# A change to a kernel

A Trainium2 kernel in raw Bass for eight cores. Each change is traced through the code before it is run; then its result is given, and at the end why.

## The inputs

From the reference program:

~~~python
kernel_name = 'mk_macaron_d1_jaxref_2048_62271c'
def setup_inputs(seed: int = 0):
    np.random.seed(seed)
    _w = jnp.asarray
    def _L0_attn_setup():
        import jax, jax.numpy as jnp
        import numpy as np
        B, T, D, H = (2, 2048, 2048, 16)
        HS = D // H
        key = jax.random.key(seed)
        ks = jax.random.split(key, 5)
        s = 0.02
        return {'x': jax.random.normal(ks[0], (B, T, D), dtype=jnp.float32), 'wq': jax.random.normal(ks[1], (D, D), dtype=jnp.float32) * s, 'wk': jax.random.normal(ks[2], (D, D), dtype=jnp.float32) * s, 'wv': jax.random.normal(ks[3], (D, D), dtype=jnp.float32) * s, 'wo': jax.random.normal(ks[4], (D, D), dtype=jnp.float32) * s}
    _L0_attn_in = _L0_attn_setup()
    def _L0_ffn_setup():
        import jax, jax.numpy as jnp
        import numpy as np
        Q_MAX = 127.0
        def _ste_round(x):
            return x + jax.lax.stop_gradient(jnp.round(x) - x)
        key = jax.random.key(seed)
        k1, k2 = jax.random.split(key)
        B, S, D_IN, D_OUT = (4, 4096, 2048, 2048)
        x = jax.random.normal(k1, (B, S, D_IN), dtype=jnp.float32)
        weight = jax.random.normal(k2, (D_OUT, D_IN), dtype=jnp.float32) / np.sqrt(D_IN)
        return {'x': x, 'weight': weight}
    _L0_ffn_in = _L0_ffn_setup()
    _d = {
        "L0_attn_x": _L0_attn_in["x"],
        "L0_attn_wq": _L0_attn_in["wq"],
        "L0_attn_wk": _L0_attn_in["wk"],
        "L0_attn_wv": _L0_attn_in["wv"],
        "L0_attn_wo": _L0_attn_in["wo"],
        "L0_ffn_weight": _L0_ffn_in["weight"],
    }
    _x0 = _d["L0_attn_x"]
    _d["L0_attn_x"] = jax.random.normal(jax.random.fold_in(jax.random.key(seed), 1), (4, 4096, 2048), dtype=_x0.dtype)
    del _x0
    return _d
~~~

## The kernel

This version passes the check below. Parts that the changes do not touch are left out, as marked.

~~~python
import numpy as np
import concourse.bass as bass
import concourse.mybir as mybir
from concourse.bass_utils import run_bass_kernel_spmd
from contextlib import ExitStack
F32 = mybir.dt.float32
BF16 = mybir.dt.bfloat16
I32 = mybir.dt.int32
AF = mybir.ActivationFunctionType
ALU = mybir.AluOpType
AX = mybir.AxisListType
D = 2048
T = 4096
NT = 32
NIC = 16
H = 16
NHG = H // 2
OWN = 16
EPS = 1e-5
SH = 256.5
WMEAN_INV = 1.0 / (D * D)
def own_tiles(j):
    return [t for t in range(NT) if (0 if (t % 4) in (0, 3) else 1) == j]
MAGIC = 12582912.0
UNITS = [u for t5 in range(8) for u in
         [("k", 0, t5), ("k", 1, t5)] + ([("q", 0, t5), ("q", 1, t5)] if t5 < 4 else [])
         + [("v", tc, t5) for tc in range(4)]]
NU = len(UNITS)
UIDX = {u: n for n, u in enumerate(UNITS)}
NORMED = [n for n, u in enumerate(UNITS) if u[0] != "v"]
NN = len(NORMED)
STEPS = [(qg, dc, side, k) for qg in range(4) for dc in range(2) for side in range(2) for k in range(4 * qg + 4)]
NS = len(STEPS)
FIRST = [s for s in range(NS) if s == 0 or STEPS[s][:2] != STEPS[s - 1][:2]]
NG = len(FIRST)
MASKS = [sum(STEPS[r][3] >= 4 * STEPS[r][0] for r in range(s)) for s in range(NS + 1)]
O_END = [4 * (t + 1) + 4 * max(0, t - 2) for t in range(OWN)]
F_END = [4 * min(t + 3, OWN) + 4 * (t + 1) for t in range(OWN)]
def unit_ends():
    ends, n = [], 0
    for u in range(NU):
        n += 8 if UNITS[u][0] == "v" else 16
        ends.append(n)
        n += u - 2 in NORMED
    return ends, n
UNIT_END, N_FILL = unit_ends()
GROUP_FILL = 8
def filled(s):
    g = sum(f <= s for f in FIRST)
    return GROUP_FILL * g + (N_FILL - GROUP_FILL * NG) * (s + 1) // NS
DONE_AT = [min(s for s in range(NS) if filled(s) >= UNIT_END[u]) for u in range(NU)]
def build():
    nc = bass.Bass("TRN2", target_bir_lowering=False)
    x0 = nc.dram_tensor("x0", [T, D], F32, kind="ExternalInput").ap()
    wqT = nc.dram_tensor("wqT", [D, D], F32, kind="ExternalInput").ap()
    wkT = nc.dram_tensor("wkT", [D, D], F32, kind="ExternalInput").ap()
    wvT = nc.dram_tensor("wvT", [D, D], F32, kind="ExternalInput").ap()
    woT = nc.dram_tensor("woT", [D, D], F32, kind="ExternalInput").ap()
    wfT = nc.dram_tensor("wfT", [D, D], F32, kind="ExternalInput").ap()
    ident_in = nc.dram_tensor("ident_in", [128, 128], F32, kind="ExternalInput").ap()
    maskd_in = nc.dram_tensor("maskd_in", [128, 128], F32, kind="ExternalInput").ap()
    msel_in = nc.dram_tensor("msel_in", [128, OWN], F32, kind="ExternalInput").ap()
    schs_in = nc.dram_tensor("schs_in", [128, 1], F32, kind="ExternalInput").ap()
    y_out = nc.dram_tensor("y_out", [OWN, 128, D], F32, kind="ExternalOutput").ap()
    s_y1own = nc.dram_tensor("s_y1own", [OWN, 128, D], F32, kind="Internal").ap()
    s_ylT = nc.dram_tensor("s_ylT", [NT, 128, NIC * 128], BF16, kind="Internal").ap()
    s_attn = nc.dram_tensor("s_attn", [OWN, 128, D], BF16, kind="Internal").ap()
    s_wq = nc.dram_tensor("s_wq", [NIC, 128, D], BF16, kind="Internal").ap()
    with ExitStack() as ctx:
        def sem(name):
            return ctx.enter_context(nc.semaphore(name))
        def sb(name, shape, dt=F32):
            return ctx.enter_context(nc.sbuf_tensor(name, shape, dt))
        def vec(name):
            return sb(name, [128, 1])
# ... lines 76 to 81 left out
        l_y1st = [sem("l_y1st0"), sem("l_y1st1")]
# ... lines 83 to 86 left out
        l_wo = sem("l_wo")
        l_wq = sem("l_wq")
# ... lines 89 to 102 left out
        v_ev = sem("v_ev")
# ... lines 104 to 128 left out
        p_u = sem("p_u")
        p_nrm = sem("p_nrm")
# ... lines 131 to 159 left out
        a0 = (nc.sbuf_base + 63) // 64 * 64
        def at(name, kb, shape, dt=F32):
            return nc.alloc_sbuf_tensor_at(name, shape, dt, offset=a0 + int(kb * 1024))
        wq = at("wq", 0, [128, NIC, D], BF16)
# ... lines 164 to 174 left out
        def x_of(t):
            return xfirst[t] if t < 3 else xbuf[t % 5]
        def xqT_of(t):
            return xqTb[2] if t == 2 else xqTb[t % 2]
# ... lines 179 to 181 left out
        wsl = [{n: at(f"w{n}_sl{i}", kb + 8 * j, [128, NIC, 256], BF16) for j, n in enumerate("kvq")}
               for i, kb in enumerate((164, 41))]
        ylstr = [at(f"ylstr{i}", kb, [128, 4, NIC, 128], BF16) for i, kb in enumerate((188, 65, 81))]
        attn_sb = at("attn_sb", 138, [128, OWN, 256], BF16)
        Pt = [at(f"Pt{i}", 146 + i, [128, 512], BF16) for i in range(4)]
        chsc = [at(f"chsc{i}", 162 + i, [128, 512], BF16) for i in range(2)]
        u2 = at("u2", 0, [128, NIC, D], BF16)
        wq2 = [at("wq2a", 64, [128, NIC // 2, D], BF16), at("wq2b", 152, [128, NIC // 2, D], BF16)]
        ybuf = [at(f"ybuf{i}", kb, [128, D]) for i, kb in enumerate((184, 192, 96, 104, 112))]
        xmC = at("xmC", 120, [128, D])
        xq2b = [at(f"xq2b{i}", 128 + 4 * i, [128, D], BF16) for i in range(2)]
        xq2T = [at(f"xq2T{i}", 136 + 4 * i, [128, NIC, 128], BF16) for i in range(2)]
        atb = [at(f"atb{i}", kb, [128, NIC, 128], BF16) for i, kb in enumerate((200, 144))]
        ps = ctx.enter_context(nc.psum_tensor("ps", [128, 4096], F32))
        def bank(i, n=512):
            return ps[:, i * 512:i * 512 + n]
        Sps = [bank(0), bank(1), bank(2)]
        obank = ps[:, 3 * 512:5 * 512].rearrange("p (b f) -> p b f", b=2)[:, :, 0:258].rearrange(
# ... lines 200 to 204 left out
        def _(y):
            def load_x(t):
                if t == 3:
                    y.wait_ge(v_wq, 12)
                if t >= 8:
                    y.wait_ge(v_y1, 4 * (t - 5) + 4)
                y.dma_start(x_of(t)[:, :], x0[t * 128:(t + 1) * 128, :]).then_inc(l_x[t % 5], 16)
            def trans_x(t):
                y.wait_ge(a_xq, t + 1)
                if t >= 3:
                    y.wait_ge(p_ffn, 4 * max(t - 2, 1) + 4)
                y.dma_start_transpose(out=xqT_of(t)[:, :, :], in_=xqb[t % 2][:, :]).then_inc(l_trx[t % 2], 16)
            def trans_y(t):
                b = t % 2
                y.wait_ge(a_yln, t + 1)
                if t >= 2:
                    y.wait_ge(l_ylT[b], 16 * (t // 2))
                y.dma_start_transpose(out=ylnT[b][:, :, :], in_=y1ln[b][:, :]).then_inc(l_tr[b], 16)
            def load_stream(m):
                t5 = m % 8
                if m < 8:
                    y.wait_ge(l_ylT[0], 16 * (2 * t5 + 2))
                    y.wait_ge(l_ylT[1], 16 * (2 * t5 + 2))
                if m == 1:
                    y.wait_ge(p_ffn, 4 * NT)
                    y.wait_ge(v_y1, 4 * NT)
                    y.wait_ge(l_wqst, 128)
                if m >= 3:
                    y.wait_ge(p_u, NU * ((m - 3) // 8) + UIDX[("v", 3, (m - 3) % 8)] + 1)
                y.dma_start(ylstr[m % 3].ap().rearrange("p q c n -> p q (c n)"),
                            s_ylT[4 * t5:4 * t5 + 4, :, :].rearrange("q p f -> p q f")).then_inc(l_str[m % 3], 16)
            for n in range(NIC):
                y.dma_start(stage[n][:, :], wfT[n * 128:(n + 1) * 128, :]).then_inc(l_st[n], 16)
# ... lines 238 to 243 left out
            for t in range(2, NT):
# ... lines 245 to 251 left out
                if t >= 17 and t < 25:
                    c = slice((t - 17) * 2, (t - 17) * 2 + 2)
                    if t == 17:
                        y.wait_ge(v_wq, NIC)
                    y.dma_start(s_wq[c, :, :].rearrange("c p f -> p c f"), wq[:, c, :]).then_inc(l_wqst, 16)
                if t == 26:
                    load_stream(0)
            load_stream(1)
            trans_y(NT - 1)
            def store_attn(hg, qg):
                y.wait_ge(v_att, NG * hg + 2 * qg + 2)
                y.dma_start(s_attn[4 * qg:4 * qg + 4, :, hg * 256:(hg + 1) * 256].rearrange("t p d -> p t d"),
                            attn_sb[:, 4 * qg:4 * qg + 4, :]).then_inc(l_atst[qg], 16)
            def load_at(t):
                y.wait_ge(l_atst[t // 4], 16 * NHG)
                if t == 1:
                    for qg in range(4):
                        y.wait_ge(l_atst[qg], 16 * NHG)
                    y.wait_ge(p_pv, NS * NHG)
                if t >= 2:
                    y.wait_ge(p_c, O_END[t - 2])
                y.dma_start_transpose(out=atb[t % 2][:, :, :], in_=s_attn[t, :, :]).then_inc(l_at[t % 2], 16)
            def load_y(t):
                if t == 2:
                    y.wait_ge(p_pv, NS * NHG)
                if t >= 5:
                    y.wait_ge(l_out[t % 5], 16 * (t // 5))
                y.dma_start(ybuf[t % 5][:, :], s_y1own[t, :, :]).then_inc(l_y[t % 5], 16)
            def trans_xq(t):
                y.wait_ge(a_xq3, t + 1)
                if t >= 2:
                    y.wait_ge(p_c, F_END[t - 2])
                y.dma_start_transpose(out=xq2T[t % 2][:, :, :], in_=xq2b[t % 2][:, :]).then_inc(l_tr2[t % 2], 16)
            def store_out(t):
                y.wait_ge(v_c, F_END[t])
                y.dma_start(y_out[t, :, :], ybuf[t % 5][:, :]).then_inc(l_out[t % 5], 16)
            for m in range(2, 11):
                load_stream(m)
            for hg in range(NHG):
                m0 = 8 * (hg + 1)
                store_attn(hg, 0)
                if hg < NHG - 1:
                    load_stream(m0 + 3)
                    store_attn(hg, 1)
                    load_stream(m0 + 4)
                    load_stream(m0 + 5)
                    store_attn(hg, 2)
                    for m in range(m0 + 6, m0 + 11):
                        if m < 8 * NHG:
                            load_stream(m)
                    store_attn(hg, 3)
                if hg == NHG - 2:
                    y.wait_ge(p_u, NU * NHG)
                    y.wait_ge(p_nrm, NN * NHG)
                    for half in range(2):
                        y.dma_start(wq2[half][:, :, :], s_wq[half * 8:half * 8 + 8, :, :].rearrange("c p f -> p c f")
                                    ).then_inc(l_wq, 16)
                    y.wait_ge(l_y1st[0], 16 * (OWN // 2))
                    y.wait_ge(l_y1st[1], 16 * (OWN // 2))
                    load_y(0)
                    load_y(1)
            store_attn(NHG - 1, 1)
            load_at(0)
            store_attn(NHG - 1, 2)
            store_attn(NHG - 1, 3)
            load_y(2)
            load_at(1)
            for t in range(OWN):
# ... lines 320 to 331 left out
        def _(g):
            g.dma_start(identb[:, :], ident_in[:, :]).then_inc(l_const, 16)
            g.dma_start(maskd[:, :], maskd_in[:, :]).then_inc(l_const, 16)
            g.dma_start(msel[:, :], msel_in[:, :]).then_inc(l_const, 16)
            g.dma_start(st_schs[:, :], schs_in[:, :]).then_inc(l_const, 16)
            def store_y1(t):
                if t < OWN:
                    g.wait_ge(v_y1, 4 * t + 4)
                    g.dma_start(s_y1own[t, :, :], y1b[t % 2][:, :]).then_inc(l_y1st[t % 2], 16)
                g.wait_ge(l_tr[t % 2], 16 * (t // 2 + 1))
                g.dma_start(s_ylT[t, :, :], ylnT[t % 2].ap().rearrange("p c n -> p (c n)")).then_inc(l_ylT[t % 2], 16)
            for t in range(3):
                store_y1(t)
            for hg in range(NHG):
                st = hg % 2
                if hg == 1:
                    for t in range(3, NT):
                        store_y1(t)
                    g.wait_ge(p_ffn, 4 * NT)
                    g.wait_ge(v_y1, 4 * NT)
                    g.wait_ge(l_wqst, 128)
                if hg >= 2:
                    g.wait_ge(p_u, NU * (hg - 1))
                c0 = hg * 256
                for n, src in (("k", wkT), ("v", wvT), ("q", wqT)):
                    g.dma_start(wsl[st][n][:, :, :], src.rearrange("(c p) o -> p c o", p=128)[:, :, c0:c0 + 256]
                                ).then_inc(l_w[st], 16)
            g.wait_ge(p_u, NU * NHG)
            g.wait_ge(p_pv, NS * (NHG - 1))
            g.dma_start(u2[:, :, :], woT.rearrange("(c p) o -> p c o", p=128)).then_inc(l_wo, 16)
        @blk.tensor
        def _(e):
            e.wait_ge(l_const, 64)
            def ffn_chunk(t, oc):
                n = 4 * t + oc
                if oc == 0:
                    e.wait_ge(l_trx[t % 2], 16 * (t // 2 + 1))
                if n >= 8:
                    e.wait_ge(v_y1, n - 7)
                for ic in range(NIC):
                    mm = e.matmul(bank(n % 8), xqT_of(t)[:, ic, :], wq[:, ic, oc * 512:(oc + 1) * 512],
                                  start=(ic == 0), stop=(ic == NIC - 1))
                mm.then_inc(p_ffn, 1)
            e.wait_ge(v_init, 5)
            e.wait_ge(v_wsum, 1)
            e.matmul(bank(5, 1), ones_f[:, :], st_mx[:, :], start=True, stop=True).then_inc(p_wsum, 1)
            e.wait_ge(l_trx[0], 16)
            e.wait_ge(l_trx[1], 16)
            for ic in range(NIC):
                e.wait_ge(v_wq, ic + 1)
                for n in range(8):
                    mm = e.matmul(bank(n), xqT_of(n // 4)[:, ic, :], wq[:, ic, n % 4 * 512:(n % 4 + 1) * 512],
                                  start=(ic == 0), stop=(ic == NIC - 1))
                    if ic == NIC - 1:
                        mm.then_inc(p_ffn, 1)
            for t in range(2, NT):
                for oc in range(4):
                    ffn_chunk(t, oc)
            def projections(hg):
                st = hg % 2
                e.wait_ge(l_w[st], 48 * (hg // 2 + 1))
                for u, (kind, j, t5) in enumerate(UNITS):
                    n = NU * hg + u
                    m = 8 * hg + t5
                    if kind == "k" and j == 0:
                        e.wait_ge(l_str[m % 3], 16 * (m // 3 + 1))
                    if n >= 2:
                        e.wait_ge(v_ev, n - 1)
                    else:
                        e.wait_ge(v_y1, 4 * NT - 1 + n)
                    for ic in range(NIC):
                        if kind == "v":
                            mm = e.matmul(pbank[n % 2][:, 0:256], ylstr[m % 3][:, j, ic, :], wsl[st]["v"][:, ic, :],
                                          start=(ic == 0), stop=(ic == NIC - 1))
                        else:
                            mm = e.matmul(pbank[n % 2], wsl[st][kind][:, ic, j * 128:(j + 1) * 128],
                                          ylstr[m % 3][:, :, ic, :], start=(ic == 0), stop=(ic == NIC - 1))
                        if ic == NIC - 1:
                            mm.then_inc(p_u, 1)
                        if kind != "v" or ic % 2 == 1:
                            yield
                    if u - 2 in NORMED:
                        q = NN * hg + NORMED.index(u - 2)
                        e.wait_ge(a_nsq, q + 1)
                        if q == 0:
                            e.wait_ge(v_y1, 4 * NT)
                        else:
                            e.wait_ge(v_nmax, q)
                        e.matmul(nbank, ones_b[:, :], chsc[q % 2][:, :], start=True, stop=True).then_inc(p_nrm, 1)
                        yield
            def scores(g):
                hg, s = g // NS, g % NS
                qg, dc, side, k = STEPS[s]
                off = max(0, k - 4 * qg) * 128
                kcol = (16 * side + k) * 128
                e.wait_ge(v_ev, NU * hg + 1 + max(UIDX[("q", dc, qg)], UIDX[("k", dc, 4 * side + k // 4)]))
                if g >= 3:
                    e.wait_ge(a_exp, g - 2)
                e.matmul(Sps[g % 3][:, off:512], Kt[hg % 2][:, dc, kcol:kcol + 128],
                         Qt[hg % 2][:, dc, qg * 512 + off:qg * 512 + 512], start=True, stop=True).then_inc(p_s, 1)
            def values(g):
                hg, s = g // NS, g % NS
                qg, dc, side, k = STEPS[s]
                kt = 16 * side + k
                if s in FIRST:
                    e.wait_ge(v_att, NG * hg + FIRST.index(s))
                e.wait_ge(v_ev, NU * hg + 1 + UIDX[("v", kt % 4, kt // 4)])
                e.wait_ge(a_exp, g + 1)
                if k >= 4 * qg:
                    e.wait_ge(v_mask, MASKS[NS] * hg + MASKS[s] + 1)
                for li in range(max(0, k - 4 * qg), 4):
                    mm = e.matmul(obank[:, li // 2, li % 2, :], Pt[g % 4][:, li * 128:(li + 1) * 128],
                                  Vh[hg % 2][:, kt, dc, :], start=(s in FIRST and li % 2 == 0),
                                  stop=(side == 1 and k == 4 * qg + li), skip_group_check=True)
                mm.then_inc(p_pv, 1)
            for _ in projections(0):
                pass
            scores(0)
            scores(1)
            for hg in range(NHG):
                fill = projections(hg + 1) if hg + 1 < NHG else iter(())
                for s in range(NS):
                    g = NS * hg + s
                    if g + 2 < NS * NHG:
                        scores(g + 2)
                    n_fill = filled(s) - (filled(s - 1) if s else 0)
                    for _ in range(n_fill - n_fill // 2):
                        next(fill, None)
                    values(g)
                    for _ in range(n_fill // 2):
                        next(fill, None)
                for _ in fill:
                    pass
            e.wait_ge(v_att, NG * NHG)
            e.wait_ge(a_exp, NS * NHG)
            n_c = 0
            def o_tile(t):
                nonlocal n_c
                e.wait_ge(l_at[t % 2], 16 * (t // 2 + 1))
                if t == 0:
                    e.wait_ge(l_wo, 16)
                for oc in range(4):
                    if n_c >= 8:
                        e.wait_ge(v_c, n_c - 7)
                    for ic in range(NIC):
                        mm = e.matmul(bank(n_c % 8), atb[t % 2][:, ic, :], u2[:, ic, oc * 512:(oc + 1) * 512],
                                      start=(ic == 0), stop=(ic == NIC - 1))
                    mm.then_inc(p_c, 1)
                    n_c += 1
            def f_tile(t):
                nonlocal n_c
                e.wait_ge(l_tr2[t % 2], 16 * (t // 2 + 1))
                if t == 0:
                    e.wait_ge(l_wq, 32)
                for oc in range(4):
                    if n_c >= 8:
                        e.wait_ge(v_c, n_c - 7)
                    for ic in range(NIC):
                        mm = e.matmul(bank(n_c % 8), xq2T[t % 2][:, ic, :],
                                      wq2[ic // 8][:, ic % 8, oc * 512:(oc + 1) * 512],
                                      start=(ic == 0), stop=(ic == NIC - 1))
                    mm.then_inc(p_c, 1)
                    n_c += 1
            o_tile(0)
            o_tile(1)
# ... lines 497 to 502 left out
        def _(a):
            a.wait_ge(v_init, 5)
            def xm_of(t):
                a.wait_ge(v_mean, t + 1)
                if t >= 1:
                    a.wait_ge(a_xq, t)
                a.activation(out=negm[:, :], in_=mv[:, 0:1], func=AF.Copy, scale=-1.0).then_inc(a_negm, 1)
                a.wait_ge(a_negm, t + 1)
                a.activation(out=xmA[:, :], in_=x_of(t)[:, :], func=AF.Identity,
                             bias=negm[:, 0:1]).then_inc(a_xm, 1)
            def sig_of(t):
                if t >= 1:
                    a.wait_ge(v_r, t)
                a.activation(out=sig1[:, :], in_=mv[:, 1:2], func=AF.Sqrt, bias=st_eps[:, 0:1]).then_inc(a_sig, 1)
            def xq_of(t):
                a.wait_ge(v_r, t + 1)
                if t >= 2:
                    a.wait_ge(l_trx[t % 2], 16 * (t // 2))
                a.activation(out=xqb[t % 2][:, :], in_=xmA[:, :], func=AF.Copy, bias=-MAGIC).then_inc(a_xq, 1)
            def square_of(t):
                a.wait_ge(v_y1, 4 * t + 4)
                if t >= 1:
                    a.wait_ge(a_sq, t)
                a.activation(out=sqA[:, :], in_=y1b[t % 2][:, :], func=AF.Square,
                             accum_out=sq2[t % 2][:, :]).then_inc(a_sq, 1)
            def sig2_of(t):
                a.wait_ge(v_var2, t + 1)
                a.activation(out=sig2[:, :], in_=var2[:, :], func=AF.Sqrt, bias=st_eps[:, 0:1]).then_inc(a_sig2, 1)
            def yln_of(t):
                b = t % 2
                a.wait_ge(v_nb, t + 1)
                if t >= 2:
                    a.wait_ge(l_tr[b], 16 * (t // 2))
                a.activation(out=y1ln[b][:, :], in_=y1b[b][:, :], func=AF.Identity, scale=inv2[b][:, 0:1],
                             bias=nb2[b][:, 0:1]).then_inc(a_yln, 1)
# ... lines 538 to 569 left out
            sig2_of(NT - 1)
            yln_of(NT - 1)
            def square_norm(hg, i):
                u = NORMED[i]
                kind, j, t5 = UNITS[u]
                q = NN * hg + i
                a.wait_ge(v_ev, NU * hg + u + 1)
                if q >= 2:
                    a.wait_ge(p_nrm, q - 1)
                src = (Kt if kind == "k" else Qt)[hg % 2]
                a.activation(out=chsc[q % 2][:, :], in_=src[:, j, t5 * 512:(t5 + 1) * 512],
                             func=AF.Square).then_inc(a_nsq, 1)
            a.wait_ge(a_sq, NT)
            def exp_bias(hg):
                a.wait_ge(v_nprod, hg + 1)
                a.activation(out=root[:, :], in_=nprod[:, :], func=AF.Sqrt).then_inc(a_root, 1)
                a.wait_ge(a_root, hg + 1)
                a.activation(out=negc[hg % 2][:, :], in_=root[:, :], func=AF.Copy, scale=-1.0).then_inc(a_negc, 1)
# ... lines 588 to 592 left out
            for hg in range(NHG):
                i = 0
                a.wait_ge(a_negc, hg + 1)
                for s, (qg, dc, side, k) in enumerate(STEPS):
# ... lines 597 to 600 left out
                        a.wait_ge(p_pv, g - 3)
                    a.activation(out=Pt[g % 4][:, off:512], in_=Sps[g % 3][:, off:512], func=AF.Exp,
                                 bias=negc[hg % 2][:, dc:dc + 1]).then_inc(a_exp, 1)
                    while hg + 1 < NHG and i < NN and (DONE_AT[NORMED[i]] + 3 <= s or s == NS - 1):
                        square_norm(hg + 1, i)
                        i += 1
                    if hg + 1 < NHG and s == min(NS - 1, DONE_AT[NORMED[-1] + 2] + 3):
                        exp_bias(hg + 1)
            a.wait_ge(p_pv, NS * NHG)
            for qg in range(4):
                a.wait_ge(l_atst[qg], 16 * NHG)
            for t in range(OWN):
                a.wait_ge(v_mean3, t + 1)
# ... lines 614 to 621 left out
                if t >= 2:
                    a.wait_ge(l_tr2[t % 2], 16 * (t // 2))
                a.activation(out=xq2b[t % 2][:, :], in_=xmC[:, :], func=AF.Copy, bias=-MAGIC).then_inc(a_xq3, 1)
        @blk.vector
        def _(v):
            n_c = 0
            def seq(ins):
                nonlocal n_c
                n_c += 1
                ins.then_inc(c_v, 1)
                v.wait_ge(c_v, n_c)
            v.memset(ones_f[:, :], 1.0).then_inc(v_init, 1)
            v.memset(ones_b[:, :], 1.0).then_inc(v_init, 1)
# ... lines 635 to 638 left out
            def stats_of(t):
                x = x_of(t)
                v.wait_ge(l_x[t % 5], 16 * (t // 5 + 1))
                for q in range(4):
                    ins = v.bn_stats(bn6[:, q, :], x[:, q * 512:(q + 1) * 512])
                seq(ins)
                if t >= 1:
                    v.wait_ge(a_sig, t)
                v.bn_aggr(mv[:, :], bn6.ap().rearrange("p a b -> p (a b)")).then_inc(v_mean, 1)
# ... lines 648 to 657 left out
            def round_of(t):
                v.tensor_scalar(out=xmA[:, :], in0=xmA[:, :], scalar1=st_g[:, 0:1], scalar2=MAGIC,
                                op0=ALU.mult, op1=ALU.add).then_inc(v_r, 1)
            def scale_of(t):
                seq(v.scalar_tensor_tensor(out=st_stb[t % 4][:, :], in0=st_a[:, :], scalar=st_inv[:, 0:1],
                                           in1=wscB[:, :], op0=ALU.mult, op1=ALU.mult))
            def y1_of(t, oc):
                b = t % 2
                v.wait_ge(p_ffn, 4 * t + oc + 1)
                if oc == 0 and t >= 2:
                    if t - 2 < OWN:
                        v.wait_ge(l_y1st[b], 16 * (t // 2))
                    v.wait_ge(a_yln, t - 1)
                c = slice(oc * 512, (oc + 1) * 512)
                v.scalar_tensor_tensor(out=y1b[b][:, c], in0=bank((4 * t + oc) % 8), scalar=st_stb[t % 4][:, 0:1],
                                       in1=x_of(t)[:, c], op0=ALU.mult, op1=ALU.add,
                                       accum_out=sum4[b][:, oc:oc + 1]).then_inc(v_y1, 1)
            def mean2_of(t):
                b = t % 2
                v.wait_ge(v_y1, 4 * t + 4)
                if t >= 2:
                    v.wait_ge(a_yln, t - 1)
                seq(v.reduce_sum(cs2[b][:, :], sum4[b][:, :], axis=AX.X))
                seq(v.tensor_scalar(out=st_msq[:, :], in0=cs2[b][:, :], scalar1=cs2[b][:, 0:1],
                                    scalar2=1.0 / (D * D), op0=ALU.mult, op1=ALU.mult))
            def var2_of(t):
                v.wait_ge(a_sq, t + 1)
                v.scalar_tensor_tensor(out=var2[:, :], in0=sq2[t % 2][:, :], scalar=1.0 / D, in1=st_msq[:, :],
                                       op0=ALU.mult, op1=ALU.subtract).then_inc(v_var2, 1)
            def scale2_of(t):
                b = t % 2
                v.wait_ge(a_sig2, t + 1)
                seq(v.reciprocal(inv2[b][:, :], sig2[:, :]))
                v.tensor_scalar(out=nb2[b][:, :], in0=cs2[b][:, :], scalar1=inv2[b][:, 0:1], scalar2=-1.0 / D,
                                op0=ALU.mult, op1=ALU.mult).then_inc(v_nb, 1)
            for n in range(1, NIC, 2):
                v.wait_ge(l_st[n], 16)
                v.tensor_reduce(wabs[:, n:n + 1], stage[n][:, :], axis=AX.X, op=ALU.add,
                                apply_absolute_value=True).then_inc(v_wabs, 1)
                if n in (3, 7, 11):
                    stats_of(n // 4)
# ... lines 699 to 715 left out
            for c in range(NIC):
# ... lines 717 to 719 left out
                v.tensor_scalar(out=wq[:, c, :], in0=wq[:, c, :], scalar1=1.0, scalar2=-1.0,
                                op0=ALU.min, op1=ALU.max).then_inc(v_wq, 1)
            stats_of(3)
            v.wait_ge(v_wq, NIC)
# ... lines 724 to 753 left out
            v.wait_ge(l_wqst, 128)
            v.wait_ge(l_y1st[0], 16 * (OWN // 2))
            v.wait_ge(l_y1st[1], 16 * (OWN // 2))
            v.wait_ge(a_sq, NT)
            v.wait_ge(l_const, 64)
            seq(v.memset(Vh[0][:, :, :, 128:129], 1.0))
            def evacuate(hg, u):
                kind, j, t5 = UNITS[u]
                n = NU * hg + u
                v.wait_ge(p_u, n + 1)
                pb = pbank[n % 2]
                if kind == "k":
                    v.tensor_copy(Kt[hg % 2][:, j, t5 * 512:(t5 + 1) * 512], pb).then_inc(v_ev, 1)
                elif kind == "q":
                    v.tensor_scalar(out=Qt[hg % 2][:, j, t5 * 512:(t5 + 1) * 512], in0=pb,
                                    scalar1=st_schs[:, 0:1], scalar2=None, op0=ALU.mult).then_inc(v_ev, 1)
                else:
                    v.tensor_copy(Vh[hg % 2][:, 4 * t5 + j, :, 0:128],
                                  pb[:, 0:256].rearrange("p (h f) -> p h f", h=2)).then_inc(v_ev, 1)
            def norm_max(hg, i):
                kind, j, t5 = UNITS[NORMED[i]]
                v.wait_ge(p_nrm, NN * hg + i + 1)
                col = 8 * j + t5 if kind == "k" else 16 + 4 * j + t5
                v.reduce_max(nmx[:, col:col + 1], nbank, axis=AX.X).then_inc(v_nmax, 1)
            def norm_product(hg):
                v.wait_ge(v_nmax, NN * (hg + 1))
                v.reduce_max(kmax[:, :], nmx[:, 0:16].rearrange("p (h n) -> p h n", h=2), axis=AX.X)
                seq(v.reduce_max(qmax[:, :], nmx[:, 16:24].rearrange("p (h n) -> p h n", h=2), axis=AX.X))
                if hg >= 1:
                    v.wait_ge(a_negc, hg)
                v.tensor_mul(nprod[:, :], kmax[:, :], qmax[:, :]).then_inc(v_nprod, 1)
            def unit(hg, u):
                evacuate(hg, u)
                if u - 2 in NORMED:
                    norm_max(hg, NORMED.index(u - 2))
                    if u - 2 == NORMED[-1]:
                        norm_product(hg)
            def mask(g):
                hg, s = g // NS, g % NS
                qg, dc, side, k = STEPS[s]
                if k >= 4 * qg:
                    c0 = (k - 4 * qg) * 128
                    p = Pt[g % 4]
                    v.wait_ge(a_exp, g + 1)
                    if side == 0:
                        v.tensor_mul(p[:, c0:c0 + 128], p[:, c0:c0 + 128], maskd[:, :]).then_inc(v_mask, 1)
                    else:
                        v.tensor_scalar(out=p[:, c0:c0 + 128], in0=p[:, c0:c0 + 128], scalar1=msel[:, k:k + 1],
                                        scalar2=None, op0=ALU.mult).then_inc(v_mask, 1)
            def normalise(n):
                hg, s = n // NG, FIRST[n % NG]
                qg, dc = STEPS[s][:2]
                v.wait_ge(p_pv, NS * hg + (FIRST + [NS])[n % NG + 1])
                seq(v.reciprocal(rsum[:, :, :], obank[:, :, :, 128]))
                if hg >= 1 and dc == 0:
                    v.wait_ge(l_atst[qg], 16 * hg)
                v.tensor_tensor(attn_sb[:, 4 * qg:4 * qg + 4, dc * 128:(dc + 1) * 128].rearrange(
                                    "p (b l) f -> p b l f", b=2), obank[:, :, :, 0:128],
                                rsum.ap().unsqueeze(3).broadcast_to([128, 2, 2, 128]), op=ALU.mult).then_inc(v_att, 1)
            for u in range(NU):
                unit(0, u)
            v.wait_ge(l_tr[0], 16 * (NT // 2))
            v.wait_ge(l_tr[1], 16 * (NT // 2))
            seq(v.memset(Vh[1][:, :, :, 128:129], 1.0))
            for hg in range(NHG):
                u = 0
                for s in range(NS):
                    mask(NS * hg + s)
                    if s in FIRST and hg + s > 0:
                        normalise(NG * hg + FIRST.index(s) - 1)
                    while hg + 1 < NHG and u < NU and DONE_AT[u] < s:
                        unit(hg + 1, u)
                        u += 1
                while hg + 1 < NHG and u < NU:
                    unit(hg + 1, u)
                    u += 1
            normalise(NG * NHG - 1)
            for qg in range(4):
                v.wait_ge(l_atst[qg], 16 * NHG)
            n_chunk = 0
            def o_chunks(t):
# ... lines 835 to 837 left out
                for oc in range(4):
                    c = slice(oc * 512, (oc + 1) * 512)
                    v.wait_ge(p_c, n_chunk + 1)
                    n_chunk += 1
                    v.tensor_tensor(yb[:, c], bank((n_chunk - 1) % 8), yb[:, c], op=ALU.add).then_inc(v_c, 1)
                    v.wait_ge(v_c, n_chunk)
                    ins = v.bn_stats(bn6[:, oc, :], yb[:, c])
# ... lines 845 to 863 left out
            def f_chunks(t):
                nonlocal n_chunk
                yb = ybuf[t % 5]
                for oc in range(4):
                    c = slice(oc * 512, (oc + 1) * 512)
                    v.wait_ge(p_c, n_chunk + 1)
                    n_chunk += 1
                    v.scalar_tensor_tensor(out=yb[:, c], in0=bank((n_chunk - 1) % 8), scalar=st_stb[t % 4][:, 0:1],
                                           in1=yb[:, c], op0=ALU.mult, op1=ALU.add).then_inc(v_c, 1)
# ... lines 873 to 918 left out
~~~

## The check

Each version is built for the chip and then run in the instruction-level simulator with its race detector on. The run must end, and the outputs must be finite and agree with the reference within bounds. A version can fail by a data race, a semaphore race, a deadlock, NaN or inf, wrong values, a read of memory that it has not written, or a refusal by the build. The simulator fills memory that was never written with NaN and refuses most reads of bytes that still belong to an earlier tile.

## Change 1, to the kernel above

~~~diff
--- before.py
+++ after.py
@@ -22,13 +22,25 @@
 def own_tiles(j):
     return [t for t in range(NT) if (0 if (t % 4) in (0, 3) else 1) == j]
 MAGIC = 12582912.0
-UNITS = [u for t5 in range(8) for u in
-         [("k", 0, t5), ("k", 1, t5)] + ([("q", 0, t5), ("q", 1, t5)] if t5 < 4 else [])
-         + [("v", tc, t5) for tc in range(4)]]
-NU = len(UNITS)
-UIDX = {u: n for n, u in enumerate(UNITS)}
-NORMED = [n for n, u in enumerate(UNITS) if u[0] != "v"]
-NN = len(NORMED)
+LATE_V = (1, 5, 2, 6, 3, 7)
+def units(t5, v=True):
+    return ([("k", 0, t5), ("k", 1, t5)] + ([("q", 0, t5), ("q", 1, t5)] if t5 < 4 else [])
+            + ([("v", tc, t5) for tc in range(4)] if v else []))
+BATCH = [[u for t5 in range(8) for u in units(t5)] for hg in range(NHG - 1)]
+BATCH.append([u for t5 in (0, 1, 2, 3, 5, 6, 7, 4) for u in units(t5, t5 not in LATE_V)])
+BATCH.append([("v", tc, t5) for t5 in LATE_V for tc in range(4)])
+UB = [sum(len(b) for b in BATCH[:g]) for g in range(len(BATCH) + 1)]
+NORMED = [[n for n, u in enumerate(b) if u[0] != "v"] for b in BATCH]
+NN = len(NORMED[0])
+STREAM = [list(dict.fromkeys(u[2] for u in b)) for b in BATCH]
+SB = [sum(len(b) for b in STREAM[:g]) for g in range(len(BATCH) + 1)]
+ALL_STREAM = [(g, t5) for g, b in enumerate(STREAM) for t5 in b]
+def uid(hg, unit):
+    g = hg if unit in BATCH[hg] else hg + 1
+    return UB[g] + BATCH[g].index(unit)
+def stream_end(m):
+    g, t5 = ALL_STREAM[m]
+    return UB[g] + max(n for n, u in enumerate(BATCH[g]) if u[2] == t5) + 1
 STEPS = [(qg, dc, side, k) for qg in range(4) for dc in range(2) for side in range(2) for k in range(4 * qg + 4)]
 NS = len(STEPS)
 FIRST = [s for s in range(NS) if s == 0 or STEPS[s][:2] != STEPS[s - 1][:2]]
@@ -36,19 +48,21 @@
 MASKS = [sum(STEPS[r][3] >= 4 * STEPS[r][0] for r in range(s)) for s in range(NS + 1)]
 O_END = [4 * (t + 1) + 4 * max(0, t - 2) for t in range(OWN)]
 F_END = [4 * min(t + 3, OWN) + 4 * (t + 1) for t in range(OWN)]
-def unit_ends():
+def unit_ends(g):
     ends, n = [], 0
-    for u in range(NU):
-        n += 8 if UNITS[u][0] == "v" else 16
+    for u in range(len(BATCH[g])):
+        n += 8 if BATCH[g][u][0] == "v" else 16
         ends.append(n)
-        n += u - 2 in NORMED
+        n += u - 2 in NORMED[g]
     return ends, n
-UNIT_END, N_FILL = unit_ends()
+UNIT_END, N_FILL = zip(*(unit_ends(g) for g in range(len(BATCH))))
 GROUP_FILL = 8
-def filled(s):
-    g = sum(f <= s for f in FIRST)
-    return GROUP_FILL * g + (N_FILL - GROUP_FILL * NG) * (s + 1) // NS
-DONE_AT = [min(s for s in range(NS) if filled(s) >= UNIT_END[u]) for u in range(NU)]
+def filled(g, s):
+    if g == NHG:
+        return min(N_FILL[g], (s + 1) * 12 // 5)
+    n = sum(f <= s for f in FIRST)
+    return GROUP_FILL * n + (N_FILL[g] - GROUP_FILL * NG) * (s + 1) // NS
+DONE_AT = [[min(s for s in range(NS) if filled(g, s) >= end) for end in UNIT_END[g]] for g in range(len(BATCH))]
 def build():
     nc = bass.Bass("TRN2", target_bir_lowering=False)
     x0 = nc.dram_tensor("x0", [T, D], F32, kind="ExternalInput").ap()
@@ -185,8 +199,10 @@
         attn_sb = at("attn_sb", 138, [128, OWN, 256], BF16)
         Pt = [at(f"Pt{i}", 146 + i, [128, 512], BF16) for i in range(4)]
         chsc = [at(f"chsc{i}", 162 + i, [128, 512], BF16) for i in range(2)]
-        u2 = at("u2", 0, [128, NIC, D], BF16)
-        wq2 = [at("wq2a", 64, [128, NIC // 2, D], BF16), at("wq2b", 152, [128, NIC // 2, D], BF16)]
+        wo_piece = [at("wo_a", 0, [128, 12, D], BF16), at("wo_b", 152, [128, 4, D], BF16)]
+        wq_piece = [at(f"wq2_{i}", kb, [128, n, D], BF16) for i, (kb, n) in enumerate(((168, 4), (57, 2), (65, 8), (49, 2)))]
+        wo_row = [(p, i) for p, n in zip(wo_piece, (12, 4)) for i in range(n)]
+        wq_row = [(p, i) for p, n in zip(wq_piece, (4, 2, 8, 2)) for i in range(n)]
         ybuf = [at(f"ybuf{i}", kb, [128, D]) for i, kb in enumerate((184, 192, 96, 104, 112))]
         xmC = at("xmC", 120, [128, D])
         xq2b = [at(f"xq2b{i}", 128 + 4 * i, [128, D], BF16) for i in range(2)]
@@ -221,7 +237,7 @@
                     y.wait_ge(l_ylT[b], 16 * (t // 2))
                 y.dma_start_transpose(out=ylnT[b][:, :, :], in_=y1ln[b][:, :]).then_inc(l_tr[b], 16)
             def load_stream(m):
-                t5 = m % 8
+                g, t5 = ALL_STREAM[m]
                 if m < 8:
                     y.wait_ge(l_ylT[0], 16 * (2 * t5 + 2))
                     y.wait_ge(l_ylT[1], 16 * (2 * t5 + 2))
@@ -230,7 +246,7 @@
                     y.wait_ge(v_y1, 4 * NT)
                     y.wait_ge(l_wqst, 128)
                 if m >= 3:
-                    y.wait_ge(p_u, NU * ((m - 3) // 8) + UIDX[("v", 3, (m - 3) % 8)] + 1)
+                    y.wait_ge(p_u, stream_end(m - 3))
                 y.dma_start(ylstr[m % 3].ap().rearrange("p q c n -> p q (c n)"),
                             s_ylT[4 * t5:4 * t5 + 4, :, :].rearrange("q p f -> p q f")).then_inc(l_str[m % 3], 16)
             for n in range(NIC):
@@ -287,30 +303,36 @@
                 y.dma_start(y_out[t, :, :], ybuf[t % 5][:, :]).then_inc(l_out[t % 5], 16)
             for m in range(2, 11):
                 load_stream(m)
-            for hg in range(NHG):
-                m0 = 8 * (hg + 1)
+            def load_wq(piece, ic, n):
+                y.dma_start(wq_piece[piece][:, :, :], s_wq[ic:ic + n, :, :].rearrange("c p f -> p c f")).then_inc(l_wq, 16)
+            for hg in range(NHG - 1):
+                m0 = SB[hg + 1]
                 store_attn(hg, 0)
-                if hg < NHG - 1:
-                    load_stream(m0 + 3)
-                    store_attn(hg, 1)
-                    load_stream(m0 + 4)
-                    load_stream(m0 + 5)
-                    store_attn(hg, 2)
-                    for m in range(m0 + 6, m0 + 11):
-                        if m < 8 * NHG:
-                            load_stream(m)
-                    store_attn(hg, 3)
-                if hg == NHG - 2:
-                    y.wait_ge(p_u, NU * NHG)
-                    y.wait_ge(p_nrm, NN * NHG)
-                    for half in range(2):
-                        y.dma_start(wq2[half][:, :, :], s_wq[half * 8:half * 8 + 8, :, :].rearrange("c p f -> p c f")
-                                    ).then_inc(l_wq, 16)
-                    y.wait_ge(l_y1st[0], 16 * (OWN // 2))
-                    y.wait_ge(l_y1st[1], 16 * (OWN // 2))
-                    load_y(0)
-                    load_y(1)
+                load_stream(m0 + 3)
+                store_attn(hg, 1)
+                load_stream(m0 + 4)
+                load_stream(m0 + 5)
+                store_attn(hg, 2)
+                for m in range(m0 + 6, m0 + 11):
+                    load_stream(m)
+                store_attn(hg, 3)
+            y.wait_ge(p_u, UB[NHG])
+            y.wait_ge(p_nrm, NN * NHG)
+            load_wq(0, 0, 4)
+            load_wq(1, 4, 2)
+            m0 = SB[NHG]
+            load_stream(m0 + 3)
+            store_attn(NHG - 1, 0)
+            load_stream(m0 + 4)
+            load_stream(m0 + 5)
             store_attn(NHG - 1, 1)
+            y.wait_ge(p_u, UB[NHG + 1])
+            load_wq(2, 6, 8)
+            load_wq(3, 14, 2)
+            y.wait_ge(l_y1st[0], 16 * (OWN // 2))
+            y.wait_ge(l_y1st[1], 16 * (OWN // 2))
+            load_y(0)
+            load_y(1)
             load_at(0)
             store_attn(NHG - 1, 2)
             store_attn(NHG - 1, 3)
@@ -351,14 +373,16 @@
                     g.wait_ge(v_y1, 4 * NT)
                     g.wait_ge(l_wqst, 128)
                 if hg >= 2:
-                    g.wait_ge(p_u, NU * (hg - 1))
+                    g.wait_ge(p_u, UB[hg - 1])
                 c0 = hg * 256
                 for n, src in (("k", wkT), ("v", wvT), ("q", wqT)):
                     g.dma_start(wsl[st][n][:, :, :], src.rearrange("(c p) o -> p c o", p=128)[:, :, c0:c0 + 256]
                                 ).then_inc(l_w[st], 16)
-            g.wait_ge(p_u, NU * NHG)
+            g.wait_ge(p_u, UB[NHG])
+            g.wait_ge(p_nrm, NN * NHG)
             g.wait_ge(p_pv, NS * (NHG - 1))
-            g.dma_start(u2[:, :, :], woT.rearrange("(c p) o -> p c o", p=128)).then_inc(l_wo, 16)
+            for piece, c in ((0, slice(0, 12)), (1, slice(12, 16))):
+                g.dma_start(wo_piece[piece][:, :, :], woT.rearrange("(c p) o -> p c o", p=128)[:, c, :]).then_inc(l_wo, 16)
         @blk.tensor
         def _(e):
             e.wait_ge(l_const, 64)
@@ -387,13 +411,14 @@
             for t in range(2, NT):
                 for oc in range(4):
                     ffn_chunk(t, oc)
-            def projections(hg):
+            def projections(g):
+                hg = min(g, NHG - 1)
                 st = hg % 2
                 e.wait_ge(l_w[st], 48 * (hg // 2 + 1))
-                for u, (kind, j, t5) in enumerate(UNITS):
-                    n = NU * hg + u
-                    m = 8 * hg + t5
-                    if kind == "k" and j == 0:
+                for u, (kind, j, t5) in enumerate(BATCH[g]):
+                    n = UB[g] + u
+                    m = SB[g] + STREAM[g].index(t5)
+                    if u == 0 or BATCH[g][u - 1][2] != t5:
                         e.wait_ge(l_str[m % 3], 16 * (m // 3 + 1))
                     if n >= 2:
                         e.wait_ge(v_ev, n - 1)
@@ -410,8 +435,8 @@
                             mm.then_inc(p_u, 1)
                         if kind != "v" or ic % 2 == 1:
                             yield
-                    if u - 2 in NORMED:
-                        q = NN * hg + NORMED.index(u - 2)
+                    if u - 2 in NORMED[g]:
+                        q = NN * hg + NORMED[g].index(u - 2)
                         e.wait_ge(a_nsq, q + 1)
                         if q == 0:
                             e.wait_ge(v_y1, 4 * NT)
@@ -424,7 +449,7 @@
                 qg, dc, side, k = STEPS[s]
                 off = max(0, k - 4 * qg) * 128
                 kcol = (16 * side + k) * 128
-                e.wait_ge(v_ev, NU * hg + 1 + max(UIDX[("q", dc, qg)], UIDX[("k", dc, 4 * side + k // 4)]))
+                e.wait_ge(v_ev, 1 + max(uid(hg, ("q", dc, qg)), uid(hg, ("k", dc, 4 * side + k // 4))))
                 if g >= 3:
                     e.wait_ge(a_exp, g - 2)
                 e.matmul(Sps[g % 3][:, off:512], Kt[hg % 2][:, dc, kcol:kcol + 128],
@@ -435,7 +460,7 @@
                 kt = 16 * side + k
                 if s in FIRST:
                     e.wait_ge(v_att, NG * hg + FIRST.index(s))
-                e.wait_ge(v_ev, NU * hg + 1 + UIDX[("v", kt % 4, kt // 4)])
+                e.wait_ge(v_ev, 1 + uid(hg, ("v", kt % 4, kt // 4)))
                 e.wait_ge(a_exp, g + 1)
                 if k >= 4 * qg:
                     e.wait_ge(v_mask, MASKS[NS] * hg + MASKS[s] + 1)
@@ -449,12 +474,12 @@
             scores(0)
             scores(1)
             for hg in range(NHG):
-                fill = projections(hg + 1) if hg + 1 < NHG else iter(())
+                fill = projections(hg + 1)
                 for s in range(NS):
                     g = NS * hg + s
                     if g + 2 < NS * NHG:
                         scores(g + 2)
-                    n_fill = filled(s) - (filled(s - 1) if s else 0)
+                    n_fill = filled(hg + 1, s) - (filled(hg + 1, s - 1) if s else 0)
                     for _ in range(n_fill - n_fill // 2):
                         next(fill, None)
                     values(g)
@@ -469,12 +494,13 @@
                 nonlocal n_c
                 e.wait_ge(l_at[t % 2], 16 * (t // 2 + 1))
                 if t == 0:
-                    e.wait_ge(l_wo, 16)
+                    e.wait_ge(l_wo, 32)
                 for oc in range(4):
                     if n_c >= 8:
                         e.wait_ge(v_c, n_c - 7)
                     for ic in range(NIC):
-                        mm = e.matmul(bank(n_c % 8), atb[t % 2][:, ic, :], u2[:, ic, oc * 512:(oc + 1) * 512],
+                        mm = e.matmul(bank(n_c % 8), atb[t % 2][:, ic, :],
+                                      wo_row[ic][0][:, wo_row[ic][1], oc * 512:(oc + 1) * 512],
                                       start=(ic == 0), stop=(ic == NIC - 1))
                     mm.then_inc(p_c, 1)
                     n_c += 1
@@ -482,13 +508,13 @@
                 nonlocal n_c
                 e.wait_ge(l_tr2[t % 2], 16 * (t // 2 + 1))
                 if t == 0:
-                    e.wait_ge(l_wq, 32)
+                    e.wait_ge(l_wq, 64)
                 for oc in range(4):
                     if n_c >= 8:
                         e.wait_ge(v_c, n_c - 7)
                     for ic in range(NIC):
                         mm = e.matmul(bank(n_c % 8), xq2T[t % 2][:, ic, :],
-                                      wq2[ic // 8][:, ic % 8, oc * 512:(oc + 1) * 512],
+                                      wq_row[ic][0][:, wq_row[ic][1], oc * 512:(oc + 1) * 512],
                                       start=(ic == 0), stop=(ic == NIC - 1))
                     mm.then_inc(p_c, 1)
                     n_c += 1
@@ -570,10 +596,10 @@
             sig2_of(NT - 1)
             yln_of(NT - 1)
             def square_norm(hg, i):
-                u = NORMED[i]
-                kind, j, t5 = UNITS[u]
+                u = NORMED[hg][i]
+                kind, j, t5 = BATCH[hg][u]
                 q = NN * hg + i
-                a.wait_ge(v_ev, NU * hg + u + 1)
+                a.wait_ge(v_ev, UB[hg] + u + 1)
                 if q >= 2:
                     a.wait_ge(p_nrm, q - 1)
                 src = (Kt if kind == "k" else Qt)[hg % 2]
@@ -601,10 +627,10 @@
                         a.wait_ge(p_pv, g - 3)
                     a.activation(out=Pt[g % 4][:, off:512], in_=Sps[g % 3][:, off:512], func=AF.Exp,
                                  bias=negc[hg % 2][:, dc:dc + 1]).then_inc(a_exp, 1)
-                    while hg + 1 < NHG and i < NN and (DONE_AT[NORMED[i]] + 3 <= s or s == NS - 1):
+                    while hg + 1 < NHG and i < NN and (DONE_AT[hg + 1][NORMED[hg + 1][i]] + 3 <= s or s == NS - 1):
                         square_norm(hg + 1, i)
                         i += 1
-                    if hg + 1 < NHG and s == min(NS - 1, DONE_AT[NORMED[-1] + 2] + 3):
+                    if hg + 1 < NHG and s == min(NS - 1, DONE_AT[hg + 1][NORMED[hg + 1][-1] + 2] + 3):
                         exp_bias(hg + 1)
             a.wait_ge(p_pv, NS * NHG)
             for qg in range(4):
@@ -757,9 +783,10 @@
             v.wait_ge(a_sq, NT)
             v.wait_ge(l_const, 64)
             seq(v.memset(Vh[0][:, :, :, 128:129], 1.0))
-            def evacuate(hg, u):
-                kind, j, t5 = UNITS[u]
-                n = NU * hg + u
+            def evacuate(g, u):
+                kind, j, t5 = BATCH[g][u]
+                n = UB[g] + u
+                hg = min(g, NHG - 1)
                 v.wait_ge(p_u, n + 1)
                 pb = pbank[n % 2]
                 if kind == "k":
@@ -771,7 +798,7 @@
                     v.tensor_copy(Vh[hg % 2][:, 4 * t5 + j, :, 0:128],
                                   pb[:, 0:256].rearrange("p (h f) -> p h f", h=2)).then_inc(v_ev, 1)
             def norm_max(hg, i):
-                kind, j, t5 = UNITS[NORMED[i]]
+                kind, j, t5 = BATCH[hg][NORMED[hg][i]]
                 v.wait_ge(p_nrm, NN * hg + i + 1)
                 col = 8 * j + t5 if kind == "k" else 16 + 4 * j + t5
                 v.reduce_max(nmx[:, col:col + 1], nbank, axis=AX.X).then_inc(v_nmax, 1)
@@ -782,12 +809,12 @@
                 if hg >= 1:
                     v.wait_ge(a_negc, hg)
                 v.tensor_mul(nprod[:, :], kmax[:, :], qmax[:, :]).then_inc(v_nprod, 1)
-            def unit(hg, u):
-                evacuate(hg, u)
-                if u - 2 in NORMED:
-                    norm_max(hg, NORMED.index(u - 2))
-                    if u - 2 == NORMED[-1]:
-                        norm_product(hg)
+            def unit(g, u):
+                evacuate(g, u)
+                if u - 2 in NORMED[g]:
+                    norm_max(g, NORMED[g].index(u - 2))
+                    if u - 2 == NORMED[g][-1]:
+                        norm_product(g)
             def mask(g):
                 hg, s = g // NS, g % NS
                 qg, dc, side, k = STEPS[s]
@@ -810,7 +837,7 @@
                 v.tensor_tensor(attn_sb[:, 4 * qg:4 * qg + 4, dc * 128:(dc + 1) * 128].rearrange(
                                     "p (b l) f -> p b l f", b=2), obank[:, :, :, 0:128],
                                 rsum.ap().unsqueeze(3).broadcast_to([128, 2, 2, 128]), op=ALU.mult).then_inc(v_att, 1)
-            for u in range(NU):
+            for u in range(len(BATCH[0])):
                 unit(0, u)
             v.wait_ge(l_tr[0], 16 * (NT // 2))
             v.wait_ge(l_tr[1], 16 * (NT // 2))
@@ -821,10 +848,10 @@
                     mask(NS * hg + s)
                     if s in FIRST and hg + s > 0:
                         normalise(NG * hg + FIRST.index(s) - 1)
-                    while hg + 1 < NHG and u < NU and DONE_AT[u] < s:
+                    while u < len(BATCH[hg + 1]) and DONE_AT[hg + 1][u] < s:
                         unit(hg + 1, u)
                         u += 1
-                while hg + 1 < NHG and u < NU:
+                while u < len(BATCH[hg + 1]):
                     unit(hg + 1, u)
                     u += 1
             normalise(NG * NHG - 1)
~~~

### Trace

1. Hunks in order.
- Constants: UNITS becomes nine BATCH lists. Batch 7 drops the v units of six t5 values, and batch 8 holds those 24 v units. UB, SB, STREAM, uid and stream_end replace the products of NU and 8.
- unit_ends, filled and DONE_AT are now per batch.
- u2 and wq2 become wo_piece (kb 0, 152) and wq_piece (kb 168, 57, 65, 49). ybuf, atb and ylstr stay.
- Sync: load_stream uses ALL_STREAM. wq is loaded as four DMAs on l_wq, at two points. load_y(0) and load_y(1) move after p_u UB[9].
- Gpsimd: wo is loaded in two DMAs on l_wo, after UB[NHG] and a new p_nrm wait.
- PE: projections(8) runs beside head group 7. l_wo waits for 32 and l_wq for 64, and the rows come through wo_row and wq_row.
- ACT and Vector: index changes, and the vector loop also evacuates batch 8.

2. Batch counts. Batches 0-6 have 8*4 + 2*8 + 2*4 = 56 units each (k 16, q 8, v 32). Batch 7 has 24 normed units plus 8 v units, so 32. Batch 8 has 24. NORMED[7] still has 24 entries, matching NN. Its last normed index is 27 (t5 4 comes last), and index 29 exists, so `u - 2 == NORMED[g][-1]` fires once. The norm counts close.

3. Streams. SB[7]=56, SB[8]=64, SB[9]=70. Sync loads 0, 1, then 2..10, then m0+3..m0+10 for hg 0..6 (last 66), then 67, 68, 69. Each m is loaded once. Before slot m%3 is overwritten, `y.wait_ge(p_u, stream_end(m - 3))` waits for its readers. That also means the earlier l_str count was met, so no two fills share a slot semaphore in flight. This closes.

4. Can batch 8 deadlock? N_FILL[8] = 24*8 = 192, and filled(8,s) = (s+1)*12//5 reaches 192 at s=79. The v units of t5 1 are batch units 0..3, first needed at s=20 (qg 1, side 0, k=4). Unit 0 ends at s=3 and unit 3 at s=13. For t5 5, unit 4 ends at s=16 and is needed at s=28; unit 7 ends at s=26 and is needed at s=31. Vector evacuates it at s=27. For t5 6, unit 15 ends at s=53 and is needed from s=71 on. Stream 68 is first used near yield 129, about s=53, while store_attn(7,0) ahead of it needs only v_att for qg 0, produced at s=16. No cycle appears.

5. Does batch 7 outrun ACT? N_FILL[7] = 24*16+8*8+24 = 472, about 2.55 yields a step plus 8 at each group start, slower than before. The norm matmul of u-2 comes at least 16 yields after that unit ends, hence at a later step than its DONE_AT. ACT squares at DONE_AT+3, and its score is already issued by the PE's lookahead of two. This closes, subject to the omitted ACT lines 597-600.

6. wo pieces in KiB. wo_a is 12*2048*2 = 48, so [0,48). This touches wsl[1].k [41,49), which is dead after `g.wait_ge(p_u, UB[NHG])`, since batch 8 needs only v at [49,57). wo_b is 16, so [152,168), over chsc [162,164), guarded by `g.wait_ge(p_nrm, NN * NHG)`, and over wsl[0].k. Apart from wq, the other tensors at low addresses sit in omitted lines. The p_pv wait for head groups 0..6 remains.

7. wq pieces in KiB. wq_0 is [168,184) over wsl[0], whose last reader is batch 6. wq_1 is [57,65), wsl[1].q, dead after UB[8]. wq_3 is [49,57), wsl[1].v, loaded after UB[9]. wq_2 is 8 rows of 4 KiB: [65,97), over ylstr[1] [65,81) and ylstr[2] [81,97), also after UB[9]. The semaphore totals 64 and 32 are the sums of all the DMAs, so a partial count cannot pass early.

8. What else lives up to 97? `ybuf` has kb 184, 192, 96, 104, 112, so ybuf[2] is [96,104). The removed wq2a was [64,96) and ended exactly there. The new wq_2 ends at 97. Is the shared KiB [96,97) used by both sides at once? In wq_2 it is piece row 7, columns 1536..2047. wq_row puts that at ic = 4+2+7 = 13, read in every f_tile at oc=3. In ybuf[2] it is columns 0..255, used by tiles 2, 7 and 12. Both are live throughout the last phase.

9. Is there an order between the writes? Sync issues `load_wq(2, 6, 8)`, load_wq(3), load_y(0), load_y(1), load_at(0), store_attn(7,2), store_attn(7,3), then load_y(2). The waits before load_y(2) are on l_y1st, l_atst, v_att and `y.wait_ge(p_pv, NS * NHG)`. None is on l_wq. The only printed wait on l_wq is the PE's in f_tile(0), after all p_pv increments, so p_pv cannot carry it. The Trainium skill's DMA page says DMAs on one queue are not ordered and only the completion semaphore orders them. The two DMA writes to [96,97) are therefore unordered.

10. Could the readers be safe anyway? f_tile(0) at oc=3 has n_c=15 and waits for v_c >= 8, which covers o_chunks of tiles 0 and 1 only; ybuf[2] is loaded and updated for tile 2. Nothing printed keeps the PE's reads of row 13 apart from those writes, and parts of o_chunks are left out. Either way the bytes cannot serve both uses: once the y data lands, row 13 holds halves of fp32 words and the values would also be wrong. Overlapping fixed addresses are routine in this file, as u2 over wq shows, so the overlap alone need not stop the build.

11. Remaining places. ybuf[0] and ybuf[1] at [184,200) and atb[0] at [200,204) overwrite ylstr[0], but follow the sync wait on p_u UB[9]. atb[1] keeps its l_atst and p_pv waits. The new matmul operands are bf16 SBUF slices of legal shape.

12. Weighing. The scheduling and counts hold. The 1 KiB overlap of wq_2 with ybuf[2] is certain, and its first conflict is the unordered pair of DMA writes, which exists on every schedule. Wrong values would come only later. The forecast is that the race detector reports a data race at SBUF [96,97) KiB of the layout.

Verdict before the run: it fails with a data race (chance of passing: 4 in 100).

### Result

The version failed with a data race.

~~~text
RaceCondition: Single-core race (core 0)
WRITE(ybuf2_112) without proper synchronization with prior op WRITE(wq2_2_108) that updates l_wq to 48, but this WRITE only waited on l_wq >= 32. Both are SDMA packets (numbered per (queue, engine) ring, over the whole run, in the order their producers registered them): prior is packets on HWDGE queue of SP (qSPDynamicHW) engines 0,1,2,3,4,5,6,7,8,9,10,11,12,13,14,15 (#222 on engine 0); current is packets on HWDGE queue of SP (qSPDynamicHW) engines 0,1,2,3,4,5,6,7,8,9,10,11,12,13,14,15 (#229 on engine 0): same ring (engine 0), but no packet from #222 up to (not including) #229 carries DMB or W [cut]
Prior Instruction I-615 :  SP DMACopy out=[dt.bfloat16@wq2_2_108_set:[[16384, 128], [2048, 8], [1, 2048]]] in=[dt.bfloat16@s_wq_set+1572864:[[2048, 128], [262144, 8], [1, 2048]]] queue=qSPDynamicHW mode=Copy oob_is_err=True cce_op=AluOpType.bypass single_packet=False ant_dge_precooked=True  update:S[l_wq]+=16
Current Instruction I-628 :  SP DMACopy out=[dt.float32@ybuf2_112_set:[[2048, 128], [1, 2048]]] in=[dt.float32@s_y1own_set+524288:[[2048, 128], [1, 2048]]] queue=qSPDynamicHW mode=Copy oob_is_err=True cce_op=AluOpType.bypass single_packet=False ant_dge_precooked=True  update:S[l_y2]+=16
~~~

## Trying a fix

Steps 8 and 9 found this: wq2_2_108 is wq_piece[2], [65,97), and ybuf2_112 is ybuf[2], [96,104). The l_wq 48 against 32 is their missing order. The bytes need disjoint homes; [48,49) becomes usable after UB[NHG + 1], while only row [60,64) suits an early load.

~~~diff
--- before.py
+++ after.py
@@ -201,7 +201,7 @@
         chsc = [at(f"chsc{i}", 162 + i, [128, 512], BF16) for i in range(2)]
         wo_piece = [at("wo_a", 0, [128, 12, D], BF16), at("wo_b", 152, [128, 4, D], BF16)]
-        wq_piece = [at(f"wq2_{i}", kb, [128, n, D], BF16) for i, (kb, n) in enumerate(((168, 4), (57, 2), (65, 8), (49, 2)))]
+        wq_piece = [at(f"wq2_{i}", kb, [128, n, D], BF16) for i, (kb, n) in enumerate(((168, 4), (60, 1), (64, 8), (48, 3)))]
         wo_row = [(p, i) for p, n in zip(wo_piece, (12, 4)) for i in range(n)]
-        wq_row = [(p, i) for p, n in zip(wq_piece, (4, 2, 8, 2)) for i in range(n)]
+        wq_row = [(p, i) for p, n in zip(wq_piece, (4, 1, 8, 3)) for i in range(n)]
         ybuf = [at(f"ybuf{i}", kb, [128, D]) for i, kb in enumerate((184, 192, 96, 104, 112))]
         xmC = at("xmC", 120, [128, D])
@@ -320,5 +320,5 @@
             y.wait_ge(p_nrm, NN * NHG)
             load_wq(0, 0, 4)
-            load_wq(1, 4, 2)
+            load_wq(1, 4, 1)
             m0 = SB[NHG]
             load_stream(m0 + 3)
@@ -328,6 +328,6 @@
             store_attn(NHG - 1, 1)
             y.wait_ge(p_u, UB[NHG + 1])
-            load_wq(2, 6, 8)
-            load_wq(3, 14, 2)
+            load_wq(2, 5, 8)
+            load_wq(3, 13, 3)
             y.wait_ge(l_y1st[0], 16 * (OWN // 2))
             y.wait_ge(l_y1st[1], 16 * (OWN // 2))
~~~

The pieces become [168,184), [60,64), [64,96) and [48,60): 4+1+8+3 = 16 rows, meeting wo_a at 48 and ybuf[2] at 96 without overlap. The early row lies inside wsl[1].q, dead after UB[NHG]; the late pieces follow UB[NHG + 1]. Four DMAs still give l_wq 64, and row order matches the loads. The remaining risk is a second fault hidden by the first, in the new batch schedule or under left-out lines; steps 2 to 5 make that unlikely. Chance of passing: 88 in 100.

The patched version passed the check.

The run confirms the disjoint layout and the hidden-fault risk did not show; the patched version was not run on a chip. It cures the fault without added waits. It gives up one early row: five rows now load before `UB[NHG + 1]` and eleven after. The text before the patch says "[48,49) becomes usable after UB[NHG + 1]"; that KiB is `wsl[1]` k, dead from `UB[NHG]`. The piece [48,60) needs the later wait because of the v slot [49,57).

## Why change 1 failed

The deciding rule is on the Trainium skill's DMA page: DMAs through one engine or queue are not ordered in their writes, and the completion semaphore shows that data has landed. Before the change, `wq2a` covered [64,96) and ended where `ybuf[2]` began. A wait alone would be no cure, and a chip would be harmed too, because the shared bytes cannot hold both weight row 13 and the y data.

The trace in hindsight. The forecast was right. Step 8 decided it, and step 9 supplied the missing wait on `l_wq`. The counts 56, 32 and 24 units, 472 and 192 fills, and `n_c` = 15 waiting for `v_c` at 8 hold. The result settles the step 10 doubt whether the build would object to the overlap: it did not, and the detector reported it. Step 9 found no direct wait on `l_wq`; the credited 32 does not contradict that, since that piece needs 48, and it is likely indirect: stream 67 follows the first two pieces on the ring, and its completion reaches Sync through PE and `p_u`. Steps 5 and 10 leaned in part on left-out lines. The fill schedule of steps 4 and 5 is supported by the patched version, which keeps it; the wrong values that step 12 expects later were never run.

To carry over. When weights are re-cut into pieces at fixed SBUF offsets, add up start plus rows times row bytes for each piece and compare the whole range with every buffer live in the same phase. For two DMA writes that meet, look for a wait, direct or carried through other engines, that covers the first one's completion before the second is issued.
